# A change to a kernel

A Trainium2 kernel in raw Bass. Each change is traced through the code before it is run; then its result is given, and at the end why.

## The inputs

From the reference program:

~~~python
kernel_name = 'mk_gnn_resnorm_d2_gnn_r16_2f83c0'
~~~

The reference program's inputs, by name, type and shape:

~~~text
x: float32 [2500, 128]
src: int32 [82500]
dst: int32 [82500]
edge_attr_100: float32 [82500, 100]
edge_weight: float32 [82500]
L0_gnn_mlp_w1: float32 [6, 100, 128]
L0_gnn_mlp_b1: float32 [6, 128]
L0_gnn_mlp_w2: float32 [6, 128, 128]
L0_gnn_mlp_b2: float32 [6, 128]
L0_gnn_conv_w1: float32 [6, 128, 128]
L0_gnn_conv_w2: float32 [6, 128, 128]
L0_gnn_conv_b2: float32 [6, 128]
L0_gnn_lin_w: float32 [6, 128, 128]
L0_gnn_lin_b: float32 [6, 128]
L1_gnn_W1: float32 [3, 128, 128]
L1_gnn_b1: float32 [3, 128]
L1_gnn_W2: float32 [3, 128, 128]
L1_gnn_b2: float32 [3, 128]
L1_gnn_eps: float32 [3]
~~~

## The kernel

This version passes the check below. Parts that the changes do not touch are left out, as marked.

~~~python
import concourse.bass as bass
from concourse import mybir
from contextlib import ExitStack
import math
P = 128
N = 2500
E = 82500
F = 128
G = 100
L0 = 6
L1 = 3
TPG = 4
GE = TPG * P
S = 6
U = 18
Q = U // S
NG = -(-E // GE)
NIT = NG // U
assert NG % U == 0 and U % S == 0
EP = NG * GE
WIN = 32
KMAX = N // WIN + 1
CH = 512
NCH = -(-N // CH)
NP = NCH * CH
START_MAX = N
NCOL = N + WIN
NB = NP // P
BG = NG // (L0 * NIT)
BT = BG * TPG
assert BG * L0 * NIT == NG and BG == Q
COUNT_MAX = 255
CUTOFF = 10.0
# ... lines 34 to 44 stand in the diff
    table_d = nc.dram_tensor("node_table", [NP, F], f32, kind="Internal").ap()
    with ExitStack() as ctx:
        def sb(name, shape, dt=f32):
# ... lines 48 to 50 left out
        def sem(name):
            return ctx.enter_context(nc.semaphore(name))
        def slot_sems(name, n=S):
            return [sem(f"{name}{i}") for i in range(n)]
        hT = sb("hT", [P, NP])
        aggT = sb("aggT", [P, NP])
        ident = sb("ident", [P, P])
        mean_mat = sb("mean_mat", [P, P])
        ones3 = sb("ones3", [3, P], bf16)
        iota = sb("iota", [P, NP], i16)
        half = sb("half", [P, 1])
        half_pi = sb("half_pi", [P, 1])
        eps_col = sb("eps_col", [P, 1])
        edge_w = sb("edge_w", [P, EW_N])
        b1_ln2 = sb("b1_ln2", [P, 1])
        b2_row = sb("b2_row", [1, F])
# ... lines 67 to 69 left out
        node_w = sb("node_w", [P, NW_N])
        cb2_ln2 = sb("cb2_ln2", [P, 1])
        gin_w = sb("gin_w", [P, GW_N])
        eps1 = sb("eps1", [P, 1])
        rel = sb("rel", [P, NG * TPG])
        cut = sb("cut", [P, NG * TPG])
        base_f = sb("base_f", [P, NG])
        base_i = sb("base_i", [P, NG], i32)
        span_max = sb("span_max", [P, 1])
        span_i = sb("span_i", [P, 1], i32)
        span_s = sb("span_s", [P, 1], i32)
        passes = sb("passes", [P, 1], i32)
        counts = sb("counts", [P, NB + 1, NCOL], bf16)
        src_f = sb("src_f", [P, NG * TPG])
        scratch = counts[:, :, :].rearrange("p b n -> p (b n)").bitcast(f32)
        dst_i, src_i, len_raw, len_mask = (scratch[:, i * NG * TPG:(i + 1) * NG * TPG] for i in range(4))
        dst_i, src_i = dst_i.bitcast(i32), src_i.bitcast(i32)
        ends, ends_all, span = (scratch[:, (4 * TPG + 2 * i) * NG:(4 * TPG + min(2 * i + 2, 5)) * NG] for i in range(3))
        ends, ends_all = (t.rearrange("p (a g) -> p a g", a=2) for t in (ends, ends_all))
        src_hot = sb("src_hot", [P, 2, NP], bf16)
        dst_hot = sb("dst_hot", [P, 2, WIN], bf16)
# ... lines 91 to 95 left out
        attr_buf = sb("attr_buf", [P, S, GE])
        attr = attr_buf[0:G]
        xT = attr_buf[:, 0:NCH, :].rearrange("p c n -> p (c n)")
        idx = sb("idx", [P, S, TPG], i32)
        rows = sb("rows", [P, S, GE])
        stage = rows[:, 0:NCH, :]
        rel_now = sb("rel_now", [P, U * TPG])
# ... lines 103 to 108 stand in the diff
        msg = sb("msg", [P, 3, GE])
        onehot = sb("onehot", [P, 3, TPG, WIN])
        msg_flat = msg[:, :, :].rearrange("p b n -> p (b n)").bitcast(bf16)
        hi, mid, lo = parts = [src_hot[:, 0, :], src_hot[:, 1, :], msg_flat[:, 0:NP]]
        ps_h, ps_w, ps_a = (psum(name, 2) for name in ("ps_h", "ps_w", "ps_a"))
# ... lines 114 to 120 stand in the diff
        b2_split, b2_in = sem("b2_split"), sem("b2_in")
        edge_w_free, node_w_free, gin_w_free = sem("edge_w_free"), sem("node_w_free"), sem("gin_w_free")
        b1_set, cb2_set, eps1_set = sem("b1_set"), sem("cb2_set"), sem("eps1_set")
        table_in = slot_sems("table_in", NCH)
        attr_in, idx_in, rows_in = slot_sems("attr_in"), slot_sems("idx_in"), slot_sems("rows_in")
        mm1_done, clamp_done, log_done, ssp_done = (slot_sems(s) for s in ("mm1_", "clamp_", "log_", "ssp_"))
        mm2_done, msg_done, hot_done, agg_done, add_done = (slot_sems(s) for s in
                                                            ("mm2_", "msg_", "hot_", "agg_", "add_"))
        exp_done = slot_sems("exp_")
        slices_set, win_set, count_slices = sem("slices_set"), sem("win_set"), sem("count_slices")
        tile_hot, tile_counted = slot_sems("tile_hot", TPG), slot_sems("tile_counted", TPG)
        count_added = sem("count_added")
        counts_ready = sem("counts_ready")
        hi_done, mid_done, lo_done, agg_sum, agg_in = (sem(s) for s in
            ("hi_done", "mid_done", "lo_done", "agg_sum", "agg_in"))
        proj_done, proj_copied = sem("proj_done"), sem("proj_copied")
        n_prod1, n_clamp, n_exp, n_act, n_ssp, n_prod2 = (sem(s) for s in
            ("n_prod1", "n_clamp", "n_exp", "n_act", "n_ssp", "n_prod2"))
        x_in = sem("x_in")
        h_done, agg_clear, z_done = sem("h_done"), sem("agg_clear"), sem("z_done")
        ln_sum, ln_mean, ln_dev, ln_sq, ln_var, ln_std, ln_inv, ln_done, ln_keep = (sem(s) for s in
            ("ln_sum", "ln_mean", "ln_dev", "ln_sq", "ln_var", "ln_std", "ln_inv", "ln_done", "ln_keep"))
        out_done = sem("out_done")
        gate = sem("gate")
        table_rows = table_d.rearrange("(c j p) f -> c p j f", j=CH // P, p=P)
        def load_passes(eng):
            eng.wait_ge(ready, 1)
            return eng.value_load(passes[0:1, 0:1], min_val=1, max_val=KMAX)
        class Uses:
            def __init__(self, eng, n):
                self.eng, self.n, self.regs = eng, n, {}
            def value(self, u, scale=1, prime=1):
                key = (u // S + prime, scale)
                if key not in self.regs:
                    self.regs[key] = self.eng.snap((self.n * Q + (key[0] + 1)) * scale)
                return self.regs[key]
            def wait(self, sems, u):
                self.eng.wait_ge(sems[u % S], self.value(u))
            def wait_count(self, sem, j):
                self.eng.wait_ge(sem, self.value(j * S))
            def wait_dma(self, sems, u, dmas=1):
                self.eng.wait_ge(sems[u % S], self.value(u, 16 * dmas, 0))
# ... lines 163 to 166 left out
        def load_most_edges(eng):
            eng.wait_ge(counts_ready, 1)
            return eng.value_load(most_edges_i[0:1, 0:1], min_val=0, max_val=COUNT_MAX + 1)
# ... lines 170 to 177 stand in the diff
                with sp.Fori(0, K) as k:
                    with sp.Fori(0, NIT) as it:
                        uses = Uses(sp, layer * (K * NIT) + k * NIT + it)
                        for u in range(U):
                            g = it * U + u
                            uses.wait(msg_done, u - S)
                            sp.dma_start(idx[:, u % S, :], src_d[bass.ds(g, 1)].rearrange("a p t -> (a p) t")
                                         ).then_inc(idx_in[u % S], 16)
                            if with_attr:
                                uses.wait(mm1_done, u - S)
                                sp.dma_start(attr[:, u % S, :], attr_d[bass.ds(g, 1)].rearrange("a p t -> (a p) t")
                                             ).then_inc(attr_in[u % S], 16)
            with sp.Fori(0, L0) as layer:
                sp.wait_ge(edge_w_free, layer + 1)
                sp.dma_start(edge_w[:, :], edge_w_d[bass.ds(layer, 1)].rearrange("a p t -> (a p) t")
                             ).then_inc(edge_w_in, 16)
                sp.dma_start(b2_row[:, :], b2_d[bass.ds(layer, 1)].rearrange("a p t -> (a p) t")
                             ).then_inc(edge_w_in, 16)
# ... lines 196 to 202 stand in the diff
            sp.wait_ge(edge_w_free, L0 + 1)
            sp.dma_start(xT, xT_d).then_inc(x_in, 16)
            most = load_most_edges(sp)
            with sp.Fori(0, L1) as g:
                sp.wait_ge(gin_w_free, g + 1)
                sp.dma_start(gin_w[:, :], gin_w_d[bass.ds(g, 1)].rearrange("a p t -> (a p) t")
                             ).then_inc(gin_w_in, 16)
                with sp.If(most > COUNT_MAX):
# ... lines 211 to 229 stand in the diff
                        uses = Uses(pool, layer * (K * NIT) + k * NIT + it)
                        for u in range(U):
                            uses.wait_dma(idx_in, u)
                            uses.wait(msg_done, u - S)
                            pool.sem_inc(gate, 1)
                            for t in range(TPG):
                                pool.indirect_dma_start(
                                    out=rows[:, u % S, t * F:(t + 1) * F], out_offset=None, in_=table_d[:, :],
# ... lines 238 to 264 stand in the diff
                for t in range(TPG):
                    mm = pe.matmul(ps_a[u % 2][:, 0:WIN], source[:, t * F:(t + 1) * F], onehot[:, u % 3, t, :],
                                   start=(t == 0), stop=(t == TPG - 1))
                mm.then_inc(agg_done[u % S], 1)
            def count_tile(uses, q):
                j, t = q // TPG, q % TPG
# ... lines 271 to 273 left out
                for b in range(NB + 1):
                    src_side = src_hot[:, q % 2, b * P:(b + 1) * P] if b < NB else ones_mat[:, :]
                    mm = pe.matmul(ps_c[:, b * WIN:(b + 1) * WIN], src_side, dst_hot[:, q % 2, :],
                                   start=(t == 0 and b % (512 // WIN) == 0), stop=(t == TPG - 1),
                                   skip_group_check=True)
                mm.then_inc(tile_counted[t], 1)
# ... lines 280 to 288 stand in the diff
                        for i in range(U + 4):
                            if i < U:
                                uses.wait_dma(attr_in, i)
                                uses.wait(ssp_done, i - 2)
                                pe.matmul(ps_h[i % 2][:, :], edge_w[0:G, EW_W1:EW_W1 + F], attr[:, i % S, :],
                                          start=True, stop=True).then_inc(mm1_done[i % S], 1)
                            u = i - 2
                            if 0 <= u < U:
# ... lines 297 to 299 left out
                                for t in range(TPG):
                                    mm = pe.matmul(ps_w[u % 2][:, t * F:(t + 1) * F], hid[:, u % 3, t * P:(t + 1) * P],
                                                   edge_w[:, EW_W2:EW_W2 + F], start=False, stop=(t == TPG - 1))
                                mm.then_inc(mm2_done[u % S], 1)
                            u = i - 4
                            if u >= 0:
                                uses.wait(msg_done, u)
                                aggregate(uses, u, msg[:, u % 3, :])
                            if i - 1 in COUNT_STEP:
                                count_tile(uses, COUNT_STEP[i - 1])
# ... lines 310 to 328 stand in the diff
                        pe.wait_ge(ln_sum, r * NCH + c + 1)
                        if c >= 2:
                            pe.wait_ge(ln_dev, r * NCH + c - 1)
                        pe.matmul(ps_h[c % 2][:, :], mean_mat[:, :], col(hT, c), start=True, stop=True
                                  ).then_inc(ln_mean, 1)
                    if c >= 1:
# ... lines 335 to 338 left out
                        pe.matmul(ps_w[d % 2][:, :], mean_mat[:, :], lg[:, d % 2, :], start=True, stop=True
                                  ).then_inc(ln_var, 1)
            layer_norm(0)
            pe.wait_ge(ln_done, NCH)
            most = load_most_edges(pe)
# ... lines 344 to 351 stand in the diff
                            uses = Uses(pe, (g + L0) * (K * NIT) + k * NIT + it)
                            for u in range(U):
                                uses.wait_dma(rows_in, u, TPG)
                                aggregate(uses, u, rows[:, u % S, :])
                with pe.Else():
                    for c in range(NCH):
                        for r, done in enumerate((hi_done, mid_done, lo_done)):
                            for b in range(NB):
                                if c == 0 and b % (CH // P) == 0:
# ... lines 361 to 367 stand in the diff
                                               counts[:, b, c * CH:c * CH + reached(c)],
                                               start=(r == 0 and b == 0), stop=(r == 2 and b == NB - 1))
                        mm.then_inc(agg_sum, 1)
                for c in range(NCH + 1):
                    if c < NCH:
                        pe.wait_ge(z_done, g * NCH + c + 1)
                        if c >= 2:
                            pe.wait_ge(n_act, (g + L0) * NCH + c - 1)
                        pe.matmul(ps_h[c % 2][:, :], gin_w[:, GW_W1:GW_W1 + F], xc[:, c % 2, :],
                                  start=True, stop=True).then_inc(n_prod1, 1)
                    if c >= 1:
# ... lines 379 to 412 stand in the diff
                        for u in range(U):
                            uses.wait(clamp_done, u)
                            act.activation(ex[:, u % 2, :], xc[:, u % 2, :], ACT.Exp).then_inc(exp_done[u % S], 1)
# ... lines 416 to 427 stand in the diff
                        act.wait_ge(ln_dev, r * NCH + c + 1)
                        if c >= 2:
                            act.wait_ge(ln_var, r * NCH + c - 1)
                        act.activation(lg[:, c % 2, :], col(hT, c), ACT.Square).then_inc(ln_sq, 1)
                    if c >= 1:
# ... lines 433 to 436 left out
                        act.activation(ex[:, d % 2, :], ps_w[d % 2][:, :], ACT.Sqrt, bias=eps_col[:, :]
                                       ).then_inc(ln_std, 1)
            layer_norm(0)
# ... lines 440 to 454 stand in the diff
                        act.wait_ge(agg_sum, g * NCH + c + 1)
                        act.copy(aggT[:, c * CH:c * CH + reached(c)], ps_t[c % 2][:, 0:reached(c)]
                                 ).then_inc(agg_in, 1)
                act.wait_ge(gin_w_in, g * 16 + 16)
                for c in range(NCH):
                    act.wait_ge(n_prod1, (g + L0) * NCH + c + 1)
                    if c >= 2:
                        act.wait_ge(n_prod2, (g + L0) * NCH + c - 1)
                    act.activation(hid[:, c % 2, :], ps_h[c % 2][:, :], ACT.Relu,
# ... lines 464 to 470 stand in the diff
                full = min((N - c * CH) // P, CH // P)
                act.dma_start(out_d[c * CH:c * CH + full * P, :].rearrange("(j p) f -> p j f", p=P),
                              stage[:, c, 0:full * F].rearrange("p (j f) -> p j f", f=F)).then_inc(out_done, 16)
                rest = min(N - c * CH, CH) - full * P
                if rest:
                    act.dma_start(out_d[c * CH + full * P:N, :], stage[0:rest, c, full * F:(full + 1) * F]
                                  ).then_inc(out_done, 16)
            act.wait_ge(out_done, 16 * (NCH + (1 if N % P else 0)))
        @block.vector
# ... lines 480 to 524 stand in the diff
                for t in range(TPG):
                    j = u * TPG + t
                    if factor:
                        op = dve.tensor_scalar(onehot[:, u % 3, t, :], win_now[:, :], rel_now[:, j:j + 1],
                                               cut_now[:, j:j + 1], ALU.is_equal, ALU.mult)
# ... lines 530 to 532 left out
                op.then_inc(hot_done[u % S], 1)
            def add_window(uses, u, it):
                start = dve.value_load(base_i[0:1, bass.ds(it * U + u, 1)], min_val=0, max_val=START_MAX)
                window = aggT[:, bass.ds(start, WIN)]
                uses.wait(agg_done, u)
                uses.wait(add_done, u - 1)
                dve.tensor_tensor(window, window, ps_a[u % 2][:, 0:WIN], ALU.add).then_inc(add_done[u % S], 1)
            def window_starts(k, turn):
                dve.tensor_copy(win_now[:, :], iota[:, bass.ds(k * WIN, WIN)]).then_inc(win_set, 1)
# ... lines 542 to 544 left out
            def count_slices_now(b, n):
                dve.tensor_copy(rel_count[:, :], rel[:, bass.ds(b * BT, BT)]).then_inc(count_slices, 1)
                dve.tensor_copy(src_count[:, :], src_f[:, bass.ds(b * BT, BT)]).then_inc(count_slices, 1)
                dve.wait_ge(count_slices, n * 2 + 2)
            def count_hot(uses, q):
                before = q - 2
                uses.wait_count(tile_counted[before % TPG], before // TPG)
                dve.tensor_scalar(dst_hot[:, q % 2, :], win_now[:, :], rel_count[:, q:q + 1], None, ALU.is_equal)
                dve.tensor_scalar(src_hot[:, q % 2, :], iota[:, :], src_count[:, q:q + 1], None, ALU.is_equal
                                  ).then_inc(tile_hot[q % TPG], 1)
            def add_counts(uses, j, b):
                start = dve.value_load(base_i[0:1, bass.ds(b * BG + j, 1)], min_val=0, max_val=START_MAX)
                window = counts[:, :, bass.ds(start, WIN)]
                uses.wait_count(tile_counted[TPG - 1], j)
# ... lines 559 to 561 left out
            def iteration_slices(it, n):
                dve.tensor_copy(rel_now[:, :], rel[:, bass.ds(it * (U * TPG), U * TPG)]).then_inc(slices_set, 1)
                dve.tensor_copy(cut_now[:, :], cut[:, bass.ds(it * (U * TPG), U * TPG)]).then_inc(slices_set, 1)
                dve.wait_ge(slices_set, n * 2 + 2)
            with dve.Fori(0, L0) as layer:
                dve.wait_ge(edge_w_in, layer * 32 + 32)
                dve.tensor_scalar(b1_ln2[:, :], edge_w[:, EW_B1:EW_B1 + 1], -LN2, None, ALU.add).then_inc(b1_set, 1)
                for r in range(3):
                    rest = b2_row[:, :] if r == 0 else b2_rest[:, r - 1, :]
                    dve.tensor_copy(b2_flat[:, r, :], rest).then_inc(b2_split, 1)
                    if r < 2:
                        dve.wait_ge(b2_split, layer * 5 + 2 * r + 1)
                        dve.tensor_tensor(b2_rest[:, r, :], rest, b2_flat[:, r, :], ALU.subtract).then_inc(b2_split, 1)
                        dve.wait_ge(b2_split, layer * 5 + 2 * r + 2)
                with dve.Fori(0, K) as k:
                    dve.wait_ge(b1_set, layer + 1)
                    dve.wait_ge(agg_clear, layer + 1)
                    window_starts(k, layer * K + k)
                    with dve.Fori(0, NIT) as it:
                        n = dve.snap(layer * (K * NIT) + k * NIT + it)
                        dve.wait_ge(win_set, (layer * K + k) * 2 + 2)
# ... lines 583 to 586 left out
                        for i in range(U + 5):
                            if i < U:
                                uses.wait(mm1_done, i)
                                dve.tensor_scalar(xc[:, i % 2, :], ps_h[i % 2][:, :], edge_w[:, EW_B1:EW_B1 + 1],
                                                  XCLAMP, ALU.add, ALU.min).then_inc(clamp_done[i % S], 1)
                            u = i - 1
                            if 0 <= u < U:
                                uses.wait(log_done, u)
                                dve.scalar_tensor_tensor(out=hid[:, u % 3, :], in0=ps_h[u % 2][:, :],
                                                         scalar=b1_ln2[:, :], in1=lg[:, u % 2, :],
                                                         op0=ALU.add, op1=ALU.max).then_inc(ssp_done[u % S], 1)
                            u = i - 3
                            if 0 <= u < U:
                                one_hot(u, True)
                                uses.wait(mm2_done, u)
                                uses.wait_dma(rows_in, u, TPG)
                                dve.tensor_tensor(msg[:, u % 3, :], ps_w[u % 2][:, :], rows[:, u % S, :], ALU.mult
                                                  ).then_inc(msg_done[u % S], 1)
# ... lines 605 to 611 left out
                dve.tensor_scalar(cb2_ln2[:, :], node_w[:, NW_CB2:NW_CB2 + 1], -LN2, None, ALU.add
                                  ).then_inc(cb2_set, 1)
                dve.wait_ge(cb2_set, layer + 1)
                for c in range(NCH + 2):
                    if c < NCH:
                        dve.wait_ge(n_prod1, layer * NCH + c + 1)
                        dve.tensor_scalar(xc[:, c % 2, :], ps_h[c % 2][:, :], node_w[:, NW_CB2:NW_CB2 + 1],
                                          XCLAMP, ALU.add, ALU.min).then_inc(n_clamp, 1)
                    if 1 <= c <= NCH:
                        d = c - 1
                        dve.wait_ge(n_act, layer * NCH + d + 1)
                        dve.scalar_tensor_tensor(out=hid[:, d % 2, :], in0=ps_h[d % 2][:, :], scalar=cb2_ln2[:, :],
                                                 in1=lg[:, d % 2, :], op0=ALU.add, op1=ALU.max).then_inc(n_ssp, 1)
                    if c >= 2:
                        d = c - 2
                        dve.wait_ge(n_prod2, layer * NCH + d + 1)
# ... lines 628 to 634 stand in the diff
                for c in range(NCH):
                    dve.tensor_tensor(col(hT, c), col(hT, c), col(xT, c), ALU.add).then_inc(ln_sum, 1)
                for c in range(NCH + 2):
                    if c < NCH:
                        dve.wait_ge(ln_mean, r * NCH + c + 1)
                        dve.tensor_tensor(col(hT, c), col(hT, c), ps_h[c % 2][:, :], ALU.subtract
                                          ).then_inc(ln_dev, 1)
                    if c >= 2:
                        d = c - 2
                        dve.wait_ge(ln_std, r * NCH + d + 1)
                        dve.reciprocal(ex[:, d % 2, :], ex[:, d % 2, :]).then_inc(ln_inv, 1)
                        dve.wait_ge(ln_inv, r * NCH + d + 1)
                        dve.tensor_tensor(col(hT, d), col(hT, d), ex[:, d % 2, :], ALU.mult).then_inc(ln_done, 1)
                        if keep:
                            dve.wait_ge(ln_done, r * NCH + d + 1)
                            dve.tensor_copy(col(xT, d), col(hT, d)).then_inc(ln_keep, 1)
            uses = Uses(dve, L0 * (K * NIT))
            uses.wait_count(count_added, -1)
            dve.tensor_reduce(most_edges[:, :], counts[:, NB, 0:N], AX.X, ALU.max).then_inc(pre, 1)
            dve.wait_ge(pre, 18)
            dve.tensor_scalar(most_edges_i[:, :], most_edges[:, :], float(COUNT_MAX + 1), None, ALU.min
                              ).then_inc(counts_ready, 1)
            dve.wait_ge(x_in, 16)
            layer_norm(0, True)
            dve.wait_ge(ln_keep, NCH)
            most = load_most_edges(dve)
            with dve.Fori(0, L1) as g:
                dve.wait_ge(gin_w_in, g * 16 + 16)
                dve.tensor_scalar(eps1[:, :], gin_w[:, GW_EPS:GW_EPS + 1], 1.0, None, ALU.add).then_inc(eps1_set, 1)
                with dve.If(most > COUNT_MAX):
                    with dve.Fori(0, K) as k:
                        dve.wait_ge(eps1_set, g + 1)
                        dve.wait_ge(agg_clear, g + (L0 + 1))
                        window_starts(k, (g + L0) * K + k)
                        with dve.Fori(0, NIT) as it:
                            n = dve.snap((g + L0) * (K * NIT) + k * NIT + it)
                            dve.wait_ge(win_set, ((g + L0) * K + k) * 2 + 2)
                            uses = Uses(dve, n)
                            iteration_slices(it, n)
                            for i in range(U + 1):
                                if i < U:
                                    one_hot(i, False)
                                if i >= 1:
                                    add_window(uses, i - 1, it)
                                    dve.sem_inc(msg_done[(i - 1) % S], 1)
                with dve.Else():
                    for c in range(NCH + 1):
                        if c < NCH:
                            dve.wait_ge(hi_done, g * NCH + c + 1)
                            dve.tensor_tensor(stage[:, c, :], ps_t[c % 2], col(hi, c), ALU.subtract
                                              ).then_inc(proj_copied, 1)
                        if c >= 1:
                            dve.wait_ge(mid_done, g * NCH + c)
                            dve.tensor_tensor(col(lo, c - 1), stage[:, c - 1, :],
                                              col(mid, c - 1), ALU.subtract).then_inc(lo_done, 1)
                for c in range(NCH + 2):
                    if c < NCH:
                        dve.wait_ge(eps1_set, g + 1)
                        dve.wait_ge(agg_in, g * NCH + c + 1)
                        if c >= 2:
                            dve.wait_ge(n_prod1, (g + L0) * NCH + c - 1)
                        dve.scalar_tensor_tensor(out=xc[:, c % 2, :], in0=col(hT, c), scalar=eps1[:, :],
                                                 in1=col(aggT, c), op0=ALU.mult, op1=ALU.add).then_inc(z_done, 1)
                    if c >= 2:
                        d = c - 2
# ... lines 700 to 706 stand in the diff
def kernel(x, src, dst, edge_attr_100, edge_weight, L0_gnn_mlp_w1, L0_gnn_mlp_b1, L0_gnn_mlp_w2, L0_gnn_mlp_b2,
           L0_gnn_conv_w1, L0_gnn_conv_w2, L0_gnn_conv_b2, L0_gnn_lin_w, L0_gnn_lin_b,
           L1_gnn_W1, L1_gnn_b1, L1_gnn_W2, L1_gnn_b2, L1_gnn_eps):
    import numpy as np
    import concourse.bacc as bacc
    from concourse.bass_utils import run_bass_kernel_spmd
    def arr(a):
        return np.asarray(a)
    def padded(a, n, value=0):
        return np.concatenate([a, np.full((n - a.shape[0],) + a.shape[1:], value, a.dtype)])
    def by_column(a):
        return np.ascontiguousarray(a.reshape(NG * TPG, P).T)
    xT = np.ascontiguousarray(padded(arr(x), NP).T)
    src_g = np.ascontiguousarray(padded(arr(src), EP).reshape(NG, TPG, P).transpose(0, 2, 1))
    src_c = by_column(padded(arr(src), EP))
    dst_c = by_column(padded(arr(dst), EP, N))
    ew_c = by_column(padded(arr(edge_weight), EP))
# ... lines 724 to 732 stand in the diff
                            arr(L1_gnn_b2)[:, :, None], eps], axis=2)
    ident = np.eye(P, dtype=np.float32)
    iota = np.ascontiguousarray(np.broadcast_to(np.arange(NP, dtype=np.int16), (P, NP)))
# ... lines 736 to 742 stand in the diff
    out = nc.dram_tensor("out", (N, F), mybir.dt.float32, kind="ExternalOutput").ap()
    gnn_program(nc, *args, out)
    return run_bass_kernel_spmd(nc, [arrays], core_ids=[0]).results[0]["out"]
~~~

## The check

Each version is built for the chip and then run in the instruction-level simulator with its race detector on. The run must end, and the outputs must be finite and agree with the reference within bounds. A version can fail by a data race, a semaphore race, a deadlock, NaN or inf, wrong values, a read of memory that it has not written, or a refusal by the build. The simulator fills memory that was never written with NaN and refuses most reads of bytes that still belong to an earlier tile. The race detector takes semaphore waits and drains, with what follows from them, as order. Queue order serves between TensorE's matmuls and transposes, except in the row-tile case below; on another engine it does not order a compute instruction's write after an earlier compute instruction's read, whatever the distance. It also counts as data races, when nothing orders them, two engines on one PSUM bank and 32-partition quadrant, reads included; two matmuls from different row tiles of one tiling mode into one bank and quadrant; and two Pool instructions in which different Q7 cores both read or both write the same 16 partitions, the cores being counted from each operand's start partition. A wait on an engine's compute instruction covers its earlier compute instructions. Most reads of SBUF or PSUM bytes last written under another tensor's name are refused, padding included.

## Change 1, to the kernel above

~~~diff
--- before.py
+++ after.py
@@ -34,11 +34,11 @@
 LN2 = math.log(2.0)
 XCLAMP = 40.0
 LN_EPS = 1e-5
-EW_W1, EW_W2, EW_CW1, EW_B1, EW_N = 0, F, 2 * F, 3 * F, 3 * F + 1
-NW_CW2, NW_LIN, NW_CB2, NW_LB, NW_N = 0, F, 2 * F, 2 * F + 1, 2 * F + 2
+EW_W1, EW_W2, EW_B1, EW_N = 0, F, 2 * F, 2 * F + 1
+NW_CW2, NW_LIN, NW_NEXT, NW_CB2, NW_LB, NW_N = 0, F, 2 * F, 3 * F, 3 * F + 1, 3 * F + 2
 GW_W1, GW_W2, GW_B1, GW_B2, GW_EPS, GW_N = 0, F, 2 * F, 2 * F + 1, 2 * F + 2, 2 * F + 3
 COUNT_STEP = {1 + q + 2 * (q // TPG): q for q in range(BT)}
-def gnn_program(nc, xT_d, src_d, srcc_d, dst_d, ew_d, attr_d, edge_w_d, b2_d, node_w_d, gin_w_d, ident_d, iota_d, out_d):
+def gnn_program(nc, xT_d, src_d, srcc_d, dst_d, ew_d, attr_d, edge_w_d, b2_d, first_w_d, node_w_d, gin_w_d, ident_d, iota_d, out_d):
     f32, i32, bf16, i16 = mybir.dt.float32, mybir.dt.int32, mybir.dt.bfloat16, mybir.dt.int16
     ACT, ALU, AX = mybir.ActivationFunctionType, mybir.AluOpType, mybir.AxisListType
     RMAX = bass.bass_isa.ReduceOp.max
@@ -103,6 +103,7 @@
         cut_now = sb("cut_now", [P, U * TPG])
         win_now = sb("win_now", [P, WIN])
         xc = sb("xc", [P, 2, GE])
+        first_w = xc[:, 1, 0:F]
         ex = sb("ex", [P, 2, GE])
         lg = sb("lg", [P, 2, GE])
         hid = sb("hid", [P, 3, GE])
@@ -114,7 +115,7 @@
         ps_pair = ctx.enter_context(nc.psum_tensor("ps_pair", [P, 1024], f32))
         ps_t = [ps_pair[:, 0:512], ps_pair[:, 512:1024]]
         ps_c = ps_pair[:, 0:(NB + 1) * WIN]
-        consts_in, consts_set = sem("consts_in"), sem("consts_set")
+        dst_in, first_in, consts_in, consts_set = sem("dst_in"), sem("first_in"), sem("consts_in"), sem("consts_set")
         pre = sem("pre")
         ends_reduced, cosine_done, ready = sem("ends_reduced"), sem("cosine_done"), sem("ready")
         edge_w_in, node_w_in, gin_w_in = sem("edge_w_in"), sem("node_w_in"), sem("gin_w_in")
@@ -170,8 +171,10 @@
         block = ctx.enter_context(nc.Block())
         @block.sync
         def _(sp):
-            for t, s in ((dst_i, dst_d), (len_raw, ew_d), (hT, xT_d), (ident, ident_d), (iota, iota_d),
-                         (src_i, srcc_d)):
+            sp.dma_start(dst_i, dst_d).then_inc(dst_in, 16)
+            sp.dma_start(first_w, first_w_d).then_inc(first_in, 16)
+            sp.dma_start(hT[:, :], xT_d).then_inc(first_in, 16)
+            for t, s in ((len_raw, ew_d), (src_i, srcc_d), (ident, ident_d), (iota, iota_d)):
                 sp.dma_start(t[:, :], s).then_inc(consts_in, 16)
             K = load_passes(sp)
             def edge_loads(layer, with_attr):
@@ -196,7 +199,7 @@
                 sp.wait_ge(b2_split, layer * 5 + 5)
                 for t in range(TPG):
                     sp.dma_start(b2_parts[:, t * F:(t + 1) * F], b2_flat[0:1, :, :]).then_inc(b2_in, 16)
-                sp.wait_ge(node_w_free, layer + 1)
+                sp.wait_ge(node_w_free, layer * 2 + 2)
                 sp.dma_start(node_w[:, :], node_w_d[bass.ds(layer, 1)].rearrange("a p t -> (a p) t")
                              ).then_inc(node_w_in, 16)
                 edge_loads(layer, True)
@@ -211,19 +214,19 @@
                     edge_loads(L0 + g, False)
         @block.gpsimd
         def _(pool):
-            pool.memset(mean_mat[:, :], 1.0 / F).then_inc(consts_set, 1)
+            pool.memset(half_pi[:, :], math.pi / 2).then_inc(consts_set, 1)
+            pool.memset(half[:, :], 0.5).then_inc(consts_set, 1)
             pool.memset(ones3[:, :], 1.0).then_inc(consts_set, 1)
             pool.memset(ones_mat[:, :], 1.0).then_inc(consts_set, 1)
-            pool.memset(half[:, :], 0.5).then_inc(consts_set, 1)
-            pool.memset(half_pi[:, :], math.pi / 2).then_inc(consts_set, 1)
+            pool.memset(mean_mat[:, :], 1.0 / F).then_inc(consts_set, 1)
             pool.memset(eps_col[:, :], LN_EPS).then_inc(consts_set, 1)
             pool.wait_ge(pre, 3)
             pool.partition_all_reduce(ends_all[:, :, :].rearrange("p a g -> p (a g)"),
                                       ends[:, :, :].rearrange("p a g -> p (a g)"), P, RMAX).then_inc(ends_reduced, 1)
             K = load_passes(pool)
-            def gather(layer):
+            def gather(layer, tables):
                 for c in range(NCH):
-                    pool.wait_ge(table_in[c], layer * 16 + 16)
+                    pool.wait_ge(table_in[c], tables * 16)
                     pool.sem_inc(gate, 1)
                 with pool.Fori(0, K) as k:
                     with pool.Fori(0, NIT) as it:
@@ -238,27 +241,30 @@
                                     in_offset=bass.IndirectOffsetOnAxis(ap=idx[:, u % S, t:t + 1], axis=0),
                                 ).then_inc(rows_in[u % S], 16)
             with pool.Fori(0, L0) as layer:
-                gather(layer)
+                gather(layer, layer + 1)
             most = load_most_edges(pool)
             with pool.If(most > COUNT_MAX):
                 with pool.Fori(L0, L0 + L1) as layer:
-                    gather(layer)
+                    gather(layer, layer + 2)
         @block.tensor
         def _(pe):
             pe.sem_inc(edge_w_free, 1)
-            pe.sem_inc(node_w_free, 1)
+            pe.sem_inc(node_w_free, 2)
             pe.sem_inc(gin_w_free, 1)
             for s in mm1_done + mm2_done + agg_done + tile_counted:
                 pe.sem_inc(s, 1)
-            pe.wait_ge(consts_in, 16 * 6)
-            pe.wait_ge(consts_set, 6)
-            K = load_passes(pe)
             def project(c, m, copied):
                 pe.wait_ge(proj_copied, copied)
                 for j in range(CH // P):
                     mm = pe.matmul(ps_t[c % 2][:, j * P:(j + 1) * P], hT[:, c * CH + j * P:c * CH + (j + 1) * P],
                                    m, start=True, stop=True)
                 mm.then_inc(proj_done, 1)
+            pe.wait_ge(first_in, 32)
+            for c in range(NCH):
+                project(c, first_w, c + 1)
+            pe.wait_ge(consts_in, 16 * 4)
+            pe.wait_ge(consts_set, 6)
+            K = load_passes(pe)
             def aggregate(uses, u, source):
                 uses.wait(hot_done, u)
                 uses.wait(add_done, u - 2)
@@ -280,9 +286,6 @@
             with pe.Fori(0, L0) as layer:
                 pe.wait_ge(edge_w_in, layer * 32 + 32)
                 pe.wait_ge(b2_in, layer * (16 * TPG) + 16 * TPG)
-                for c in range(NCH):
-                    pe.wait_ge(h_done, layer * NCH + NCH)
-                    project(c, edge_w[:, EW_CW1:EW_CW1 + F], layer * NCH + c + 1)
                 with pe.Fori(0, K) as k:
                     with pe.Fori(0, NIT) as it:
                         uses = Uses(pe, layer * (K * NIT) + k * NIT + it)
@@ -310,19 +313,24 @@
                 pe.sem_inc(edge_w_free, 1)
                 pe.wait_ge(node_w_in, layer * 16 + 16)
                 pe.wait_ge(add_done[(U - 1) % S], (layer + 1) * (K * (NIT * Q)) + 1)
-                for c in range(NCH + 1):
+                for c in range(NCH + 2):
                     if c < NCH:
                         if c >= 2:
                             pe.wait_ge(n_ssp, layer * NCH + c - 1)
                         pe.matmul(ps_h[c % 2][:, :], node_w[:, NW_CW2:NW_CW2 + F], col(aggT, c),
                                   start=True, stop=True).then_inc(n_prod1, 1)
-                    if c >= 1:
-                        d = c - 1
+                    d = c - 1
+                    if 0 <= d < NCH:
                         pe.wait_ge(n_ssp, layer * NCH + d + 1)
                         if d >= 2:
-                            pe.wait_ge(h_done, layer * NCH + NCH + d - 1)
+                            pe.wait_ge(h_done, layer * NCH + d - 1)
                         pe.matmul(ps_w[d % 2][:, :], node_w[:, NW_LIN:NW_LIN + F], hid[:, d % 2, :],
                                   start=True, stop=True).then_inc(n_prod2, 1)
+                    d = c - 2
+                    if d >= 0:
+                        pe.wait_ge(h_done, layer * NCH + d + 1)
+                        project(d, node_w[:, NW_NEXT:NW_NEXT + F], layer * NCH + NCH + d + 1)
+                pe.sem_inc(node_w_free, 1)
             def layer_norm(r):
                 for c in range(NCH + 1):
                     if c < NCH:
@@ -344,8 +352,8 @@
             with pe.Fori(0, L1) as g:
                 pe.wait_ge(gin_w_in, g * 16 + 16)
                 for c in range(NCH):
-                    pe.wait_ge(h_done, g * NCH + (L0 + 1) * NCH)
-                    project(c, ident[:, :], g * NCH + L0 * NCH + c + 1)
+                    pe.wait_ge(h_done, g * NCH + L0 * NCH)
+                    project(c, ident[:, :], g * NCH + (L0 + 1) * NCH + c + 1)
                 with pe.If(most > COUNT_MAX):
                     with pe.Fori(0, K) as k:
                         with pe.Fori(0, NIT) as it:
@@ -361,7 +369,7 @@
                                     pe.wait_ge(done, g * NCH + b // (CH // P) + 1)
                                 if r == 0 and b == 0:
                                     if c < 2:
-                                        pe.wait_ge(proj_copied, g * NCH + (L0 + 1) * NCH + 2)
+                                        pe.wait_ge(proj_copied, g * NCH + (L0 + 2) * NCH + 2)
                                     else:
                                         pe.wait_ge(agg_in, g * NCH + c - 1)
                                 mm = pe.matmul(ps_t[c % 2][:, 0:reached(c)], parts[r][:, b * P:(b + 1) * P],
@@ -379,34 +387,34 @@
                         d = c - 1
                         pe.wait_ge(n_act, (g + L0) * NCH + d + 1)
                         if d >= 2:
-                            pe.wait_ge(h_done, (g + L0) * NCH + NCH + d - 1)
+                            pe.wait_ge(h_done, (g + L0) * NCH + d - 1)
                         pe.matmul(ps_w[d % 2][:, :], gin_w[:, GW_W2:GW_W2 + F], hid[:, d % 2, :],
                                   start=True, stop=True).then_inc(n_prod2, 1)
             layer_norm(1)
             for c in range(NCH):
                 pe.wait_ge(ln_done, NCH + c + 1)
-                project(c, ident[:, :], (L0 + L1) * NCH + c + 1)
+                project(c, ident[:, :], (L0 + L1 + 1) * NCH + c + 1)
         @block.scalar
         def _(act):
             act.preload_act_table_set("natural_log_exp_and_others")
             act.sem_inc(proj_copied, 2)
             for s in exp_done + log_done:
                 act.sem_inc(s, 1)
+            def project(table, c):
+                act.wait_ge(proj_done, table * NCH + c + 1)
+                act.copy(stage[:, c, :], ps_t[c % 2]).then_inc(proj_copied, 1)
+                act.wait_ge(proj_copied, table * NCH + c + 3)
+                act.dma_start(table_rows[c], stage[:, c, :].rearrange("p (j f) -> p j f", f=F)
+                              ).then_inc(table_in[c], 16)
+            for c in range(NCH):
+                project(0, c)
             act.wait_ge(consts_set, 6)
             act.wait_ge(pre, 4)
             act.activation(cut[:, :], cut[:, :], ACT.Sin, bias=half_pi[:, :], scale=-math.pi / CUTOFF
                            ).then_inc(cosine_done, 1)
+            act.preload_act_table_set("natural_log_exp_and_others")
             K = load_passes(act)
-            def project(layer):
-                for c in range(NCH):
-                    act.wait_ge(proj_done, layer * NCH + c + 1)
-                    act.copy(stage[:, c, :], ps_t[c % 2]).then_inc(proj_copied, 1)
-                    act.wait_ge(proj_copied, layer * NCH + c + 3)
-                    act.dma_start(table_rows[c], stage[:, c, :].rearrange("p (j f) -> p j f", f=F)
-                                  ).then_inc(table_in[c], 16)
             with act.Fori(0, L0) as layer:
-                act.preload_act_table_set("natural_log_exp_and_others")
-                project(layer)
                 with act.Fori(0, K) as k:
                     with act.Fori(0, NIT) as it:
                         uses = Uses(act, layer * (K * NIT) + k * NIT + it)
@@ -416,12 +424,17 @@
                             uses.wait(exp_done, u)
                             act.activation(lg[:, u % 2, :], ex[:, u % 2, :], ACT.Ln, bias=half[:, :], scale=0.5
                                            ).then_inc(log_done[u % S], 1)
-                for c in range(NCH):
-                    act.wait_ge(n_clamp, layer * NCH + c + 1)
-                    act.activation(ex[:, c % 2, :], xc[:, c % 2, :], ACT.Exp).then_inc(n_exp, 1)
-                    act.wait_ge(n_exp, layer * NCH + c + 1)
-                    act.activation(lg[:, c % 2, :], ex[:, c % 2, :], ACT.Ln, bias=half[:, :], scale=0.5
-                                   ).then_inc(n_act, 1)
+                for c in range(NCH + 2):
+                    if c < NCH:
+                        act.wait_ge(n_clamp, layer * NCH + c + 1)
+                        act.activation(ex[:, c % 2, :], xc[:, c % 2, :], ACT.Exp).then_inc(n_exp, 1)
+                        act.wait_ge(n_exp, layer * NCH + c + 1)
+                        act.activation(lg[:, c % 2, :], ex[:, c % 2, :], ACT.Ln, bias=half[:, :], scale=0.5
+                                       ).then_inc(n_act, 1)
+                    if c >= 2:
+                        project(layer + 1, c - 2)
+            for c in range(NCH):
+                act.wait_ge(table_in[c], 16 * (L0 + 1))
             def layer_norm(r):
                 for c in range(NCH + 1):
                     if c < NCH:
@@ -440,15 +453,16 @@
             most = load_most_edges(act)
             with act.Fori(0, L1) as g:
                 with act.If(most > COUNT_MAX):
-                    project(g + L0)
+                    for c in range(NCH):
+                        project(g + (L0 + 1), c)
                     act.sem_inc(agg_in, NCH)
                 with act.Else():
                     for c in range(NCH + 1):
                         if c < NCH:
-                            act.wait_ge(proj_done, (g + L0) * NCH + c + 1)
+                            act.wait_ge(proj_done, (g + (L0 + 1)) * NCH + c + 1)
                             act.copy(col(hi, c), ps_t[c % 2]).then_inc(hi_done, 1)
                         if c >= 1:
-                            act.wait_ge(proj_copied, (g + L0) * NCH + c + 2)
+                            act.wait_ge(proj_copied, (g + (L0 + 1)) * NCH + c + 2)
                             act.copy(col(mid, c - 1), stage[:, c - 1, :]).then_inc(mid_done, 1)
                     act.wait_ge(agg_clear, g + (L0 + 1))
                     for c in range(NCH):
@@ -464,7 +478,7 @@
                                    bias=gin_w[:, GW_B1:GW_B1 + 1]).then_inc(n_act, 1)
             layer_norm(1)
             for c in range(NCH):
-                done = (L0 + L1) * NCH + c
+                done = (L0 + L1 + 1) * NCH + c
                 act.wait_ge(proj_done, done + 1)
                 act.copy(stage[:, c, :], ps_t[c % 2]).then_inc(proj_copied, 1)
                 act.wait_ge(proj_copied, done + 3)
@@ -480,45 +494,44 @@
         def _(dve):
             for s in clamp_done + ssp_done + msg_done + hot_done + add_done + tile_hot + [count_added]:
                 dve.sem_inc(s, 1)
-            dve.wait_ge(consts_in, 16 * 6)
+            dve.wait_ge(dst_in, 16)
             dst_f = rel
-            dve.tensor_copy(dst_f[:, :], dst_i[:, :]).then_inc(pre, 1)
+            dve.tensor_copy(dst_f[:, :], dst_i).then_inc(pre, 1)
             dve.wait_ge(pre, 1)
             grouped = dst_f[:, :].rearrange("p (g t) -> p g t", t=TPG)
             dve.tensor_reduce(base_f[:, :], grouped, AX.X, ALU.min)
             dve.tensor_reduce(ends[:, 1, :], grouped, AX.X, ALU.max).then_inc(pre, 1)
             dve.wait_ge(pre, 2)
             dve.tensor_scalar(ends[:, 0, :], base_f[:, :], -1.0, None, ALU.mult).then_inc(pre, 1)
-            dve.tensor_scalar(cut[:, :], len_raw[:, :], 0.0, CUTOFF, ALU.max, ALU.min).then_inc(pre, 1)
-            dve.tensor_scalar(len_mask[:, :], len_raw[:, :], 0.0, None, ALU.is_ge).then_inc(pre, 1)
-            dve.wait_ge(pre, 5)
-            dve.scalar_tensor_tensor(out=len_raw[:, :], in0=len_raw[:, :], scalar=CUTOFF, in1=len_mask[:, :],
+            dve.wait_ge(consts_in, 16 * 4)
+            dve.tensor_scalar(cut[:, :], len_raw, 0.0, CUTOFF, ALU.max, ALU.min).then_inc(pre, 1)
+            dve.tensor_scalar(len_mask, len_raw, 0.0, None, ALU.is_ge).then_inc(pre, 1)
+            dve.tensor_copy(src_f[:, :], src_i).then_inc(pre, 1)
+            dve.wait_ge(ends_reduced, 1)
+            dve.tensor_scalar(base_f[:, :], ends_all[:, 0, :], -1.0, None, ALU.mult).then_inc(pre, 1)
+            dve.tensor_tensor(span, ends_all[:, 0, :], ends_all[:, 1, :], ALU.add).then_inc(pre, 1)
+            dve.wait_ge(pre, 8)
+            dve.tensor_reduce(span_max[:, :], span, AX.X, ALU.max).then_inc(pre, 1)
+            dve.wait_ge(pre, 9)
+            dve.tensor_copy(span_i[:, :], span_max[:, :]).then_inc(pre, 1)
+            dve.wait_ge(pre, 10)
+            dve.tensor_scalar(span_s[:, :], span_i[:, :], WIN.bit_length() - 1, None, ALU.arith_shift_right
+                              ).then_inc(pre, 1)
+            dve.wait_ge(pre, 11)
+            dve.tensor_scalar(passes[:, :], span_s[:, :], 1.0, None, ALU.add).then_inc(pre, 1)
+            dve.wait_ge(pre, 12)
+            dve.sem_inc(ready, 1)
+            dve.tensor_tensor(grouped, grouped, base_f[:, :].unsqueeze(2).broadcast_to([P, NG, TPG]),
+                              ALU.subtract).then_inc(pre, 1)
+            dve.scalar_tensor_tensor(out=len_raw, in0=len_raw, scalar=CUTOFF, in1=len_mask,
                                      op0=ALU.is_le, op1=ALU.mult).then_inc(pre, 1)
             dve.wait_ge(cosine_done, 1)
             dve.tensor_scalar(cut[:, :], cut[:, :], 1.0, 0.5, ALU.add, ALU.mult).then_inc(pre, 1)
-            dve.wait_ge(pre, 7)
-            dve.tensor_tensor(cut[:, :], cut[:, :], len_raw[:, :], ALU.mult).then_inc(pre, 1)
-            dve.wait_ge(ends_reduced, 1)
-            dve.tensor_scalar(base_f[:, :], ends_all[:, 0, :], -1.0, None, ALU.mult).then_inc(pre, 1)
-            dve.tensor_tensor(span[:, :], ends_all[:, 0, :], ends_all[:, 1, :], ALU.add).then_inc(pre, 1)
-            dve.wait_ge(pre, 10)
-            dve.tensor_copy(src_f[:, :], src_i[:, :]).then_inc(pre, 1)
-            dve.tensor_tensor(grouped, grouped, base_f[:, :].unsqueeze(2).broadcast_to([P, NG, TPG]),
-                              ALU.subtract).then_inc(pre, 1)
-            dve.tensor_reduce(span_max[:, :], span[:, :], AX.X, ALU.max).then_inc(pre, 1)
-            dve.wait_ge(pre, 13)
-            dve.tensor_copy(span_i[:, :], span_max[:, :]).then_inc(pre, 1)
-            dve.wait_ge(pre, 14)
-            dve.tensor_scalar(span_s[:, :], span_i[:, :], WIN.bit_length() - 1, None, ALU.arith_shift_right
-                              ).then_inc(pre, 1)
             dve.wait_ge(pre, 15)
-            dve.tensor_scalar(passes[:, :], span_s[:, :], 1.0, None, ALU.add).then_inc(pre, 1)
+            dve.tensor_tensor(cut[:, :], cut[:, :], len_raw, ALU.mult).then_inc(pre, 1)
             dve.memset(aggT[:, :], 0.0).then_inc(agg_clear, 1)
             dve.wait_ge(pre, 16)
-            dve.wait_ge(agg_clear, 1)
-            dve.sem_inc(h_done, NCH)
-            dve.sem_inc(ready, 1)
-            dve.memset(counts[:, :, :], 0.0).then_inc(pre, 1)
+            dve.memset(scratch, 0.0).then_inc(pre, 1)
             dve.wait_ge(pre, 17)
             K = load_passes(dve)
             def one_hot(u, factor):
@@ -628,7 +641,7 @@
                         dve.scalar_tensor_tensor(out=col(hT, d), in0=ps_w[d % 2][:, :],
                                                  scalar=node_w[:, NW_LB:NW_LB + 1], in1=col(hT, d),
                                                  op0=ALU.add, op1=ALU.add).then_inc(h_done, 1)
-                dve.wait_ge(h_done, layer * NCH + 2 * NCH)
+                dve.wait_ge(h_done, layer * NCH + NCH)
                 dve.sem_inc(node_w_free, 1)
                 dve.memset(aggT[:, :], 0.0).then_inc(agg_clear, 1)
             def layer_norm(r, keep):
@@ -700,7 +713,7 @@
                         dve.wait_ge(n_prod2, (g + L0) * NCH + d + 1)
                         dve.tensor_scalar(col(hT, d), ps_w[d % 2][:, :], gin_w[:, GW_B2:GW_B2 + 1], None, ALU.add
                                           ).then_inc(h_done, 1)
-                dve.wait_ge(h_done, (g + L0 + 2) * NCH)
+                dve.wait_ge(h_done, (g + L0 + 1) * NCH)
                 dve.sem_inc(gin_w_free, 1)
                 dve.memset(aggT[:, :], 0.0).then_inc(agg_clear, 1)
             layer_norm(1, False)
@@ -724,9 +737,11 @@
     attr = np.ascontiguousarray(padded(arr(edge_attr_100), EP).reshape(NG, GE, G).transpose(0, 2, 1))
     w1 = np.zeros((L0, P, F), np.float32)
     w1[:, :G] = arr(L0_gnn_mlp_w1)
-    edge_w = np.concatenate([w1, arr(L0_gnn_mlp_w2), arr(L0_gnn_conv_w1), arr(L0_gnn_mlp_b1)[:, :, None]], axis=2)
+    edge_w = np.concatenate([w1, arr(L0_gnn_mlp_w2), arr(L0_gnn_mlp_b1)[:, :, None]], axis=2)
+    first_w = np.ascontiguousarray(arr(L0_gnn_conv_w1)[0])
+    next_w = np.roll(arr(L0_gnn_conv_w1), -1, axis=0)
     b2_row = np.ascontiguousarray(arr(L0_gnn_mlp_b2)[:, None, :])
-    node_w = np.concatenate([arr(L0_gnn_conv_w2), arr(L0_gnn_lin_w), arr(L0_gnn_conv_b2)[:, :, None],
+    node_w = np.concatenate([arr(L0_gnn_conv_w2), arr(L0_gnn_lin_w), next_w, arr(L0_gnn_conv_b2)[:, :, None],
                              arr(L0_gnn_lin_b)[:, :, None]], axis=2)
     eps = np.ascontiguousarray(np.broadcast_to(arr(L1_gnn_eps)[:, None, None], (L1, P, 1)))
     gin_w = np.concatenate([arr(L1_gnn_W1), arr(L1_gnn_W2), arr(L1_gnn_b1)[:, :, None],
@@ -736,7 +751,7 @@
     nc = bacc.Bacc("TRN2", target_bir_lowering=False, num_devices=1)
     arrays, args = {}, []
     for name, a in (("xT", xT), ("src", src_g), ("src_by_column", src_c), ("dst", dst_c), ("edge_len", ew_c), ("attr", attr),
-                    ("edge_w", edge_w), ("b2_row", b2_row), ("node_w", node_w), ("gin_w", gin_w),
+                    ("edge_w", edge_w), ("b2_row", b2_row), ("first_w", first_w), ("node_w", node_w), ("gin_w", gin_w),
                     ("ident", ident), ("iota", iota)):
         arrays[f"in_{name}"] = a
         args.append(nc.dram_tensor(f"in_{name}", a.shape, mybir.dt.from_np(a.dtype), kind="ExternalInput").ap())
~~~

### Trace

1. Hunks in order.
- Constants: `NW_NEXT` joins `node_w`; `EW_CW1` leaves `edge_w`.
- `first_w` aliases `xc[:, 1, 0:F]`.
- Semaphores `dst_in` and `first_in` are added.
- SP prologue: loads are split over `dst_in`, `first_in` and `consts_in` (4 DMAs). The `node_w_free` wait becomes `layer * 2 + 2`.
- Pool: memsets are reordered; `gather` takes a table count.
- PE: `node_w_free` is primed by 2. Table 0 is projected in the prologue, and tables 1 to 6 at the end of each layer's node phase from `hT` and `node_w`, into `ps_t`, followed by `pe.sem_inc(node_w_free, 1)`. `proj_copied` and `h_done` counts shift.
- ACT: `project(table, c)` moves to the prologue and node loop; `table_in` waits follow the layers.
- DVE: the prologue and `pre` are renumbered, `counts` is cleared through `scratch`, and the seeding of `h_done` goes.
- Host: `first_w`, and `next_w` rolled by one layer.

2. Sizes: NCH = 5, NP = 2560, NB = 20, NG = 162, NIT = 9. `node_w` grows by 512 bytes per partition and `edge_w` shrinks by 512, so space is unchanged.

3. Does the new `pre` numbering hold? Increments: copy 1, max 2, negate 3, cut 4, mask 5, src_f 6, base_f 7, span 8, span_max 9, span_i 10, span_s 11, passes 12, grouped 13, len_raw 14, cut 15, cut product 16, memset 17. The later `dve.wait_ge(pre, 18)` meets the reduce. Pool at 3 sees both `ends` halves; ACT at 4 sees `cut`. The in-place write of `len_raw` follows a wait at 12. The `scratch` memset follows `dve.wait_ge(pre, 16)`, and Pool's read of `ends` is covered by `ends_reduced`. `counts` holds 21 * 2532 = 53172 bf16, an even number, so the f32 view covers it all under the same tensor. Closed.

4. Who writes `first_w`, and may DVE overwrite it? The DMA adds 16 to `first_in`; PE waits 32, the total of both DMAs. DVE first writes `xc[:, 1, :]` at i = 1 after `uses.wait(mm1_done, i)`. That matmul is later on PE than the prologue projections, so their reads are covered. `hT` reaches DVE through PE's chain too. `iota` comes under `consts_in` 64. Closed.

5. Do the projection counts deadlock? `proj_copied` starts at 2. Table 0: c = 0 waits for 1, c = 2 for 3 (copy 0), c = 4 for 5. In layer 0's node phase, `project(0)` waits for 6 and 7 is present; `project(2)` waits for 8, which is the copy of chunk 0.
- PE, c = 2: prod1(2), prod2(1), project(0).
- DVE, c = 2: clamp(2), ssp(1), h(0).
- ACT, c = 2: exp/log(2), then project(1, 0), waiting `proj_done` 6.

No link points backwards: clamp(3) needs prod1(3), issued after project(0), which needs only h(0). At c = 6 PE projects chunk 4 and ACT copies it. In GIN, g = 0, the wait `(L0 + 2) * NCH + 2` = 42 equals 2 + 35 + 5. `gather(6, 8)` wants table 7, the eighth write. Closed.

6. Can projections strike PSUM still used by counting? `ps_c` spans both banks of `ps_pair`. The first `project` of a node phase waits on `h_done`, which is later on DVE than that layer's `add_counts`. In the other direction, counting at i = 2 of the next layer should follow ACT's copies through log and `ssp_done`; the wait at that point is among lines 297 to 299, left out. For `stage` over `rows`: DVE's `msg` reads precede its clamps, which ACT awaits, and Pool awaits `table_in` before refilling. No fault is shown here.

7. When may `node_w` be reloaded? Layer 1's DMA waits for `node_w_free` 4: prime 2, one from DVE and one from PE in layer 0. No other increments can supply that 4, since later ones need the load itself. What does PE's increment prove? The lines are

`project(d, node_w[:, NW_NEXT:NW_NEXT + F], layer * NCH + NCH + d + 1)`
`pe.sem_inc(node_w_free, 1)`

The increment is a separate instruction with no wait on `proj_done` before it. By the Trainium skill's PSUM page, a semaphore increment on a trailing sequencer instruction fires once earlier work is dispatched, not when it completes. DVE guards its own with `dve.wait_ge(h_done, layer * NCH + NCH)`. DVE's part proves only n_prod2(4), issued before project(3) and project(4). SP's other waits in layer 1 are `edge_w_free` 2, given before the node phase, and `b2_split` 10, from DVE, which needs neither project(3) nor project(4). If `sem_inc` is such an instruction, the DMA into `node_w` is unordered against the last reads of `NW_NEXT`. The builder's lowering of `sem_inc` is not printed, so this stays probable.

8. Who protects `hT` after the last layer? In layer 5 PE still makes table 6 and reads `hT` for it. PE order at the end: c = 4 gives prod1(4), prod2(3), project(2); c = 5 gives prod2(4), project(3); c = 6 gives project(4). DVE's last wait on PE is `n_prod2` at 5 * 5 + 4 + 1 = 30, which covers project(0) to project(2) and nothing later.

9. What does DVE wait for before writing `hT` again? After h(4) come `wait_ge(h_done, 30)`, its own; the `aggT` memset; `count_added`, which `dve.sem_inc` primes; `pre` 18, its own; and `x_in` 16. Then `layer_norm(0, True)` starts at once with

`dve.tensor_tensor(col(hT, c), col(hT, c), col(xT, c), ALU.add).then_inc(ln_sum, 1)`

The open question is whether `x_in` carries PE's progress. SP issues it after `sp.wait_ge(edge_w_free, L0 + 1)` = 7: prime 1 plus six increments, each given before that layer's node loop. So it does not follow project(3) or project(4). The increment lines of `count_added` (559 to 561) are left out, but they stand in `add_counts`, run in edge phases before these projections.

10. Could another chain cover it? ACT's new waits on `table_in` order ACT only; DVE next waits on `ln_mean`, after all five adds. PE's wait on `ln_sum` is the wrong direction. The adds to columns 1536 to 2047 and 2048 to 2559 therefore write bytes that project(3) and project(4) read, with no order. In the kernel before, the last L0 projection from `hT` came ahead of layer 5's edge phase, so DVE's waits covered it. That table 6 is never gathered changes nothing about its read.

11. Remaining places. `node_w` is not reloaded after layer 5. The roll puts `conv_w1[l + 1]` in layer l, as tables 1 to 5 need. `consts_set` still totals 6.

12. Forecast: the missing wait before `layer_norm(0, True)` is an unordered read and write of `hT` on every schedule, since no semaphore path exists. The `node_w` reload in layer 1 would be met earlier, and is the same class. No deadlock or wrong count was found, so a data race is expected.

Verdict before the run: it fails with a data race (chance of passing: 5 in 100).

### Result

The version failed with a data race.

~~~text
RaceCondition: Single-core race (core 0)
WRITE(node_w) without proper synchronization with prior op READ(node_w) which is PE instruction #3938, but this WRITE is only synchronized with PE instructions through #3930. The current op is SDMA packets on HWDGE queue of SP (qSPDynamicHW) engines 0,1,2,3,4,5,6,7,8,9,10,11,12,13,14,15 (#344 on engine 0).
Prior Instruction I-2072 :  PE Matmult out=[dt.float32@ps_pair_set+384:[[1024, 128], [1, 128]]] in=[dt.float32@node_w_set+256:[[386, 128], [1, 128]], dt.float32@hT_set+2432:[[2560, 128], [1, 128]]] start_tensor_calc=True stop_tensor_calc=True tile_size=(128, 128) tile_position=(0, 0)  update:S[proj_done]++1
Current Instruction I-105 :  SP DMACopy out=[dt.float32@node_w_set:[[386, 128], [1, 386]], R64[SP_bcreg0_lo:SP_bcreg0_hi]] in=[dt.float32@in_node_w_set:R[SP_tmp_103][[386, 128], [1, 386]], R64[SP_bcreg0_lo:SP_bcreg0_hi]] queue=qSPDynamicHW mode=Copy oob_is_err=True cce_op=AluOpType.bypass single_packet=False ant_dge_precooked=True  update:S[node_w_in]+=16
~~~

## Trying a fix

Step 7 found it: PE #3938 reads `node_w+256` and `hT+2432`, project(4)'s last matmul, which SP's `node_w` reload does not follow; cover ends at #3930. `node_w_free` needs `proj_done` first. Steps 8 to 10 show the same slip on `hT`, mended likewise.

~~~diff
--- before.py
+++ after.py
@@ -331,4 +331,5 @@
                         pe.wait_ge(h_done, layer * NCH + d + 1)
                         project(d, node_w[:, NW_NEXT:NW_NEXT + F], layer * NCH + NCH + d + 1)
+                pe.wait_ge(proj_done, layer * NCH + 2 * NCH)
                 pe.sem_inc(node_w_free, 1)
             def layer_norm(r):
@@ -669,4 +670,5 @@
                               ).then_inc(counts_ready, 1)
             dve.wait_ge(x_in, 16)
+            dve.wait_ge(proj_done, (L0 + 1) * NCH)
             layer_norm(0, True)
             dve.wait_ge(ln_keep, NCH)
~~~

Table 0 brings `proj_done` to 5 and layer l to 5l + 10, so PE's release now follows the last read of `NW_NEXT`. DVE's wait for 35 covers the six later tables before `hT` changes. All increments come from PE in order, so neither wait can race. Each projection depends only on `h_done` and earlier copies, so no deadlock should arise. Remaining risk lies in left-out lines and in a later fault that this stop hid. Chance of passing: 86 in 100.

The patched version passed the check.

The run confirms that the patched version passes; it was not run on a chip. The patch cures the fault and keeps the change. The single wait for 35 also holds the first adds of chunks 0 to 2, whose projection reads DVE's wait on `n_prod2` already covered. No run tested the DVE hunk alone, so its need rests on the code. The forecast's "depends only on `h_done` and earlier copies" is false for table 0, which waits `first_in` 32, and for the projections after `layer_norm(1)`, which wait on `ln_done`.

## Why change 1 failed

The deciding rule is the Trainium skill's PSUM page: an increment on a sequencer instruction other than a drain, with no covering wait or drain before it, shows dispatch, not completion. Before the change `node_w` had no `NW_NEXT`; its last TensorE reads in a layer were the `n_prod2` matmuls, which DVE awaited before its own increment. By that page a chip is exposed too: the load may overwrite weights still to be read. Whether timing would hit it is not run.

The trace in hindsight. The forecast was right. Step 7 reached the reported pair and the same boundary: "DVE's part proves only n_prod2(4), issued before project(3) and project(4)". It rested on a guess about how `sem_inc` is lowered, and the message settles that doubt. Step 12 put the `hT` write before `layer_norm(0, True)` first in its finding, though it also said the `node_w` reload "would be met earlier", and that one was reported. The `hT` fault of steps 8 to 10 was not reported in any run. The patched version does not have it, since its wait on `proj_done` covers table 6. Step 6 leaned on left-out lines 297 to 299, step 9 on 559 to 561. Steps 7 to 10 hold and decide the case.

To carry over. When a change adds TensorE reads of a reloaded buffer after the last matmul another engine waits on, check that the reload is ordered after a semaphore attached to the last new matmul or to a later one, or after a drain that follows it, directly or through a wait placed before the releasing increment. A separate increment that merely follows the matmul is not enough. Check each later writer of the matmul's other operand as well.
